# Start-up phase rebalanced: output-weight centring split between ScalarE and GpSimd, its PSUM scratch moved to banks 0 and 1, and the first two projections regrouped on TensorE

A Trainium2 kernel in raw Bass, reviewed for correctness before it was run.

## The reference

~~~python
import numpy as np
import jax
import jax.numpy as jnp
def _softmax(x, axis=-1):
    return jax.nn.softmax(x, axis=axis)
def _gelu(x):
    return jax.nn.gelu(x, approximate=True)
def _silu(x):
    return jax.nn.silu(x)
def _sigmoid(x):
    return jax.nn.sigmoid(x)
def _layernorm(x, axis=-1, eps=1e-05):
    m = jnp.mean(x, axis=axis, keepdims=True)
    v = jnp.var(x, axis=axis, keepdims=True)
    return (x - m) / jnp.sqrt(v + eps)
def _scatter_add(tgt, idx, src, axis=0):
    return tgt.at[idx].add(src)
def _segment_sum(src, seg, n):
    return jax.ops.segment_sum(src, seg, n)
kernel_name = 'mk_sandwich_d1_jaxref_r4_da72ca'
def setup_inputs(seed: int=0):
    np.random.seed(seed)
    _w = jnp.asarray
    def _L0_attn_setup():
        import jax, jax.numpy as jnp
        import numpy as np
        DIM = 256
        DIM_HEAD = 64
        HEADS = DIM // DIM_HEAD
        B, N = (2, 512)
        LN_EPS = 1e-05
        RMS_EPS = 1e-08
        def _rmsnorm(x, gamma):
            d = x.shape[-1]
            norm = jnp.linalg.norm(x, axis=-1, keepdims=True) * d ** (-0.5)
            return x / jnp.maximum(norm, RMS_EPS) * gamma
        def _layernorm(x, gamma, beta):
            mu = jnp.mean(x, axis=-1, keepdims=True)
            var = jnp.var(x, axis=-1, keepdims=True)
            return (x - mu) * jax.lax.rsqrt(var + LN_EPS) * gamma + beta
        key = jax.random.key(seed)
        ks = jax.random.split(key, 8)
        s = DIM ** (-0.5)
        return {'x': jax.random.normal(ks[0], (B, N, DIM), dtype=jnp.float32), 'ln_gamma': jnp.ones((DIM,), jnp.float32), 'ln_beta': jnp.zeros((DIM,), jnp.float32), 'q_gamma': jnp.ones((DIM_HEAD,), jnp.float32), 'k_gamma': jnp.ones((DIM_HEAD,), jnp.float32), 'w_q': jax.random.normal(ks[1], (DIM, DIM), jnp.float32) * s, 'w_k': jax.random.normal(ks[2], (DIM, DIM), jnp.float32) * s, 'w_v': jax.random.normal(ks[3], (DIM, DIM), jnp.float32) * s, 'w_o': jax.random.normal(ks[4], (DIM, DIM), jnp.float32) * s, 'b_o': jnp.zeros((DIM,), jnp.float32)}
    _L0_attn_in = _L0_attn_setup()
    def _L0_ffn_setup():
        import jax, jax.numpy as jnp
        import numpy as np
        B, S, H, E = (2, 2048, 256, 8)
        SCALE = 0.5
        key = jax.random.key(seed)
        k1, k2 = jax.random.split(key)
        x = jax.random.normal(k1, (B, S, H), dtype=jnp.float32)
        gate_w = jax.random.normal(k2, (E, H), dtype=jnp.float32) * 0.02
        coeff = SCALE * (1.0 + 0.05 * jnp.arange(E, dtype=jnp.float32))
        expert_w = coeff[:, None, None] * jnp.eye(H, dtype=jnp.float32)
        return {'x': x, 'gate_w': gate_w, 'expert_w': expert_w}
    _L0_ffn_in = _L0_ffn_setup()
    _d = {'L0_attn_x': _L0_attn_in['x'], 'L0_attn_ln_gamma': _L0_attn_in['ln_gamma'], 'L0_attn_ln_beta': _L0_attn_in['ln_beta'], 'L0_attn_q_gamma': _L0_attn_in['q_gamma'], 'L0_attn_k_gamma': _L0_attn_in['k_gamma'], 'L0_attn_w_q': _L0_attn_in['w_q'], 'L0_attn_w_k': _L0_attn_in['w_k'], 'L0_attn_w_v': _L0_attn_in['w_v'], 'L0_attn_w_o': _L0_attn_in['w_o'], 'L0_attn_b_o': _L0_attn_in['b_o'], 'L0_ffn_gate_w': _L0_ffn_in['gate_w'], 'L0_ffn_expert_w': _L0_ffn_in['expert_w']}
    _x0 = _d['L0_attn_x']
    _d['L0_attn_x'] = jax.random.normal(jax.random.fold_in(jax.random.key(seed), 1), (2, 2048, 256), dtype=_x0.dtype)
    del _x0
    return _d
def reference(L0_attn_x, L0_attn_ln_gamma, L0_attn_ln_beta, L0_attn_q_gamma, L0_attn_k_gamma, L0_attn_w_q, L0_attn_w_k, L0_attn_w_v, L0_attn_w_o, L0_attn_b_o, L0_ffn_gate_w, L0_ffn_expert_w):
    def _L0_attn_ref(x, ln_gamma, ln_beta, q_gamma, k_gamma, w_q, w_k, w_v, w_o, b_o):
        import jax, jax.numpy as jnp
        import numpy as np
        DIM = 256
        DIM_HEAD = 64
        HEADS = DIM // DIM_HEAD
        B, N = (2, 512)
        LN_EPS = 1e-05
        RMS_EPS = 1e-08
        def _rmsnorm(x, gamma):
            d = x.shape[-1]
            norm = jnp.linalg.norm(x, axis=-1, keepdims=True) * d ** (-0.5)
            return x / jnp.maximum(norm, RMS_EPS) * gamma
        def _layernorm(x, gamma, beta):
            mu = jnp.mean(x, axis=-1, keepdims=True)
            var = jnp.var(x, axis=-1, keepdims=True)
            return (x - mu) * jax.lax.rsqrt(var + LN_EPS) * gamma + beta
        h, dh = (HEADS, DIM_HEAD)
        xn = _layernorm(x, ln_gamma, ln_beta)
        def proj(w):
            y = xn @ w.T
            b, n, _ = y.shape
            return y.reshape(b, n, h, dh).transpose(0, 2, 1, 3)
        q = proj(w_q)
        k = proj(w_k)
        v = proj(w_v)
        qn = _rmsnorm(q, q_gamma) * dh ** (-0.5)
        kn = _rmsnorm(k, k_gamma)
        sim = jnp.einsum('bhid,bhjd->bhij', qn, kn)
        attn = jax.nn.softmax(sim, axis=-1)
        out = jnp.einsum('bhij,bhjd->bhid', attn, v)
        b, _, n, _ = out.shape
        out = out.transpose(0, 2, 1, 3).reshape(b, n, h * dh)
        return out @ w_o.T + b_o
    def _L0_ffn_ref(x, gate_w, expert_w):
        import jax, jax.numpy as jnp
        import numpy as np
        B, S, H, E = (2, 2048, 256, 8)
        SCALE = 0.5
        scores = jnp.einsum('bsh,eh->bse', x, gate_w)
        chosen = jnp.argmax(scores, axis=-1)
        onehot = jax.nn.one_hot(chosen, gate_w.shape[0], dtype=x.dtype)
        expert_out = jnp.einsum('bsh,efh->bsef', x, expert_w)
        return x + jnp.einsum('bsef,bse->bsf', expert_out, onehot)
    x = L0_attn_x
    x = x + _layernorm(_L0_attn_ref(_layernorm(x, axis=-1), L0_attn_ln_gamma, L0_attn_ln_beta, L0_attn_q_gamma, L0_attn_k_gamma, L0_attn_w_q, L0_attn_w_k, L0_attn_w_v, L0_attn_w_o, L0_attn_b_o), axis=-1)
    x = x + _layernorm(_L0_ffn_ref(_layernorm(x, axis=-1), L0_ffn_gate_w, L0_ffn_expert_w), axis=-1)
    return x
_drawn_inputs = setup_inputs
def setup_inputs(seed=0):
    import zlib
    import numpy as np
    out = dict(_drawn_inputs(seed))
    spreads = {'L0_attn_ln_gamma': (1.0, 0.2),
     'L0_attn_ln_beta': (0.0, 0.1),
     'L0_attn_q_gamma': (1.0, 0.2),
     'L0_attn_k_gamma': (1.0, 0.2),
     'L0_attn_b_o': (0.0, 0.1)}
    factors = {}
    for name, (base, spread) in spreads.items():
        noise = np.random.default_rng([zlib.crc32(name.encode()), seed]).standard_normal(out[name].shape)
        drawn = base * np.exp(spread * noise) if base else spread * noise
        out[name] = jnp.asarray(drawn.astype(out[name].dtype))
    for name, factor in factors.items():
        out[name] = (out[name] * factor).astype(out[name].dtype)
    return out
~~~

## The kernel before

This version passed the check below.

Parts that the change does not touch are left out, as marked.

~~~python
import math
from contextlib import ExitStack
import concourse.bass as bass
from concourse import mybir
def build(nc, x, wqkvT, woT, weT, wgT, ln_gamma, ln_beta, q_gamma, k_gamma, b_o, out):
    f32, f32r, u32 = mybir.dt.float32, mybir.dt.float32r, mybir.dt.uint32
    f16, bf16 = mybir.dt.float16, mybir.dt.bfloat16
    ALU, ACT, AX = mybir.AluOpType, mybir.ActivationFunctionType, mybir.AxisListType
    P = 128
    NB, N, D = x.shape
    DH = q_gamma.shape[0]
    H = D // DH
    KH = D // P
    NE = wgT.shape[1]
    NT = N // P
    TG = 4
    NG = NT // TG
    QB = 1024
    NQB = N // QB
    QT = QB // P
    BANK = 512
    STEPS = NQB * NT
    FIRST = 6
    LAG = 7
    OUT = 2
    NEF, NHI, NLO = 6, 7, 4
    VL = DH + 2
    VS = VL + DH
    LN_OPS = 2 * TG + 1
    LN_EPS, RMS_EPS = 1e-5, 1e-8
    KSCALE = 32.0
    QMAX = 512.0
    TOP = 10.5
    NTOK = NB * N
    RW = D + 3
    NPG = NTOK // P + NE - 1
    NSL = 2 * -(-NPG // 2)
    NPR = NSL // 2
    PASSES = [(0, 0, 4), (1, 0, 2), (1, 2, 3), (1, 3, 4)]
    GATE, PAGE = 5, 18
    MAGIC = 1.5 * 2.0 ** 23
    TIDS = NE + 9
    NOT, NU = 6, 4
    EARLY = (NT - NE + 1) // 2
    AHEAD = EARLY
    DG = D + NE
    NP = NT // 2
    with ExitStack() as ctx:
        def sb(name, shape, dt):
            return ctx.enter_context(nc.sbuf_tensor(name, shape, dt))
        def sem(name):
            return ctx.enter_context(nc.semaphore(name))
# ... lines 53 to 67 left out
        XT = NT - (NEF - 4) * QB // D
# ... lines 69 to 88 left out
        IN_K = 2 * H * N // 2 // (2 * RW)
# ... lines 90 to 137 left out
        MT = TG * max(gb - ga for _, ga, gb in PASSES)
# ... lines 139 to 141 left out
        LATE = NSL - 2 * EARLY
        MARKS = (len(PASSES) + 1) * NE
# ... lines 144 to 164 left out
        banks = ctx.enter_context(nc.psum_tensor("banks", [P, 8 * BANK], f32))
        def bank(i, n=1):
            return banks[:, i * BANK:(i + n) * BANK]
        ps_S = [bank(2 * i, 2) for i in range(3)]
# ... lines 169 to 172 left out
        ps_V = [bank(4)[:, 0:D], bank(5)[:, 0:D]]
        ps_VG = [bank(4)[:, 0:DG], bank(5)[:, 0:DG]]
        ps_TQ = bank(6).bitcast(f16)[:, 0:H * P]
        ps_TK = bank(7).bitcast(f16)[:, 0:H * P]
        ps_Y = [[bank(2 + i % 2 * 2 + t)[:, 0:DG] for t in range(2)] for i in range(NP)]
        ps_R = bank(6)[:, D:D + (MT + 1) * NE].rearrange("p (t e) -> p t e", e=NE)
        ps_TX = [bank(i).rearrange("p (k t c) -> p k t c", k=KH, t=2) for i in range(2)]
        ps_U = [bank(2 + i).rearrange("p (t c) -> p t c", t=2) for i in range(NU)]
        ps_T3 = [bank(i).rearrange("p (k t c) -> p k t c", k=KH, t=2) for i in range(2)]
        ps_WT = bank(6).rearrange("p (k n) -> p k n", k=KH)
        ps_BT = bank(7)[:, 0:KH]
        ps_WG = bank(7)[:, 16:16 + KH * NE].rearrange("p (k e) -> p k e", k=KH)
        ps_BG = bank(7)[0:3, 64:64 + NE]
        ps_BQ = bank(6, 2)[0:3, 0:3 * D]
        ps_sum = bank(4)[:, 0:3]
        ps_mT = [bank(i)[0:H, 2 * P:3 * P] for i in (0, 6)]
        ps_mB = [bank(i)[:, 3 * P:3 * P + H] for i in (0, 6)]
        ps_gm = bank(5)[:, 0:NE]
        WSLOTS = NT // 2 // KH
        raw_we = x_all[:, 0:KH * WSLOTS, :].rearrange("p (k e) d -> p k e d", k=KH)
        raw_q = q_T[:, :].bitcast(f32)
        raw_wqkv = raw_q[:, 0:KH * 3 * D].rearrange("p (k n) -> p k n", k=KH)
        raw_wo = raw_q[:, KH * 3 * D:KH * 4 * D].rearrange("p (k n) -> p k n", k=KH)
        raw_wg = sb("raw_wg", [P, KH, NE], f32)
        CQ, CESC, CV, CIV = (c_[:, i:i + 1] for i in range(4))
# ... lines 198 to 222 left out
        rows_d = nc.dram_tensor("rows_d", (NSL * P, RW), f32).ap()
# ... lines 224 to 241 left out
        ALL = H * STEPS
        END = 3
# ... lines 244 to 312 left out
        def _(pool):
# ... lines 314 to 360 left out
                pool.tensor_copy(x1_all[:, gi * TG:(gi + 1) * TG, D + 2].bitcast(u32), tid[:, (b * NG + gi) * TG:(b * NG + gi + 1) * TG]).then_inc(s_tid, 1)
            def scatter_tile(b, i):
                p, gb = [(p, gb) for p, (pb, ga, gb) in enumerate(PASSES) if pb == b and ga <= i // TG < gb][0]
                pool.wait_ge(s_pg, p * PAGE + PAGE)
                pool.wait_ge(s_xn, b * NT + i + 1)
                pool.wait_ge(s_tid, TIDS + b * NG + gb)
                pool.wait_ge(s_init, 16)
                pool.indirect_dma_start(out=rows_d, out_offset=bass.IndirectOffsetOnAxis(ap=rowat[:, b * NT + i:b * NT + i + 1], axis=0),
                                        in_=x1_all[:, i, :], in_offset=None).then_inc(s_sc, 16)
            pool.wait_ge(s_const, 1)
            for b in range(0, NB):
                for gi in range(0, NG):
                    for t in range(TG):
                        n = (b * NG + gi) * TG + t
                        qn = qk_n[t % 2][:, 0:D]
                        qv = qn.rearrange("p (h d) -> p h d", h=H)
                        pool.wait_ge(s_qkn, n + 1)
                        pool.tensor_tensor(qv, qv, spread(gq[:, :], 1, H), ALU.mult).then_inc(s_qg, 1)
                        pool.wait_ge(s_qg, n + 1)
                        if n > 0:
                            pool.wait_ge(s_qs, n)
                        pool.tensor_tensor(q_sq[:, :], qn, qn, ALU.mult).then_inc(s_q2, 1)
                        if n == 0:
                            pool.wait_ge(s_wh, KH + 2)
                            pool.tensor_tensor(wo_l[:, :, 0:D], raw_wo, wo_h[:, :, 0:D].bitcast(f32), ALU.subtract).then_inc(s_wf, 1)
                        if b:
                            scatter_tile(b - 1, n % NT)
# ... lines 388 to 409 left out
            for q in range(NPR):
                for t in range(tiles(q)):
                    pool.wait_ge(s_fin, 2 * q + t + 1)
                    pool.indirect_dma_start(out=out_rows, out_offset=bass.IndirectOffsetOnAxis(ap=rt[q][:, t, D + 2:D + 3].bitcast(u32), axis=0),
                                            in_=ot[q % NOT][:, t, :], in_offset=None, bounds_check=NTOK - 1, oob_is_err=False).then_inc(s_o[q % NOT], 16)
        @block.scalar
        def _(act):
            for col, src in ((gam, ln_gamma), (bet, ln_beta)):
                for k in range(KH):
                    act.dma_start(col[:, k:k + 1], src[k * P:(k + 1) * P].rearrange("(p o) -> p o", o=1)).then_inc(s_small, 16)
            act.wait_ge(s_ones, 1)
            act.activation(warm[:, :], ones[:, 0:1], ACT.Sqrt).then_inc(s_prepA, 1)
            def prepare():
                act.wait_ge(s_wq, 16)
                act.activation(sq[1].rearrange("p (k d) -> p k d", k=KH), raw_wqkv[:, :, 2 * D:3 * D], ACT.Square,
                               accum_out=part[:, 0:1]).then_inc(s_prepA, 1)
                act.wait_ge(s_small, 128)
                act.activation(sq[0][:, 0:KH], gam[:, :], ACT.Square, accum_out=part[:, 1:2]).then_inc(s_prepA, 1)
                act.activation(sq[0][:, KH:2 * KH], bet[:, :], ACT.Square, accum_out=part[:, 2:3]).then_inc(s_prepA, 1)
                for k in range(KH):
                    act.activation(wqkv_h[:, k, 0:3 * D], raw_wqkv[:, k, :], ACT.Copy, scale=gam[:, k:k + 1]).then_inc(s_wh, 1)
                act.wait_ge(s_wgc, 1)
                act.activation(wqkv_h[:, :, 3 * D:], raw_wg[:, :, :], ACT.Copy).then_inc(s_wh, 1)
                act.activation(ones3[:, :], ones[:, :], ACT.Copy).then_inc(s_bh, 1)
            def prepare_bias():
                act.wait_ge(s_bq, 1)
                act.activation(bq_hi, ps_BQ, ACT.Copy).then_inc(s_bh, 1)
                act.wait_ge(s_prep, 6)
                act.activation(tmp[7], tmp[6], ACT.Sqrt).then_inc(s_prepA, 1)
            def transposed_output_weights():
                act.wait_ge(s_woc, 3)
                act.activation(wo_h[:, :, 0:D], raw_wo, ACT.Copy).then_inc(s_wh, 1)
                act.wait_ge(s_WT, 1)
                act.activation(wo_T, ps_WT, ACT.Copy).then_inc(s_wt, 1)
                act.activation(bo_T, ps_BT, ACT.Copy).then_inc(s_wt, 1)
            def gate_of_output():
                act.wait_ge(s_WG, 1)
                act.activation(wo_h[:, :, D:], ps_WG, ACT.Copy).then_inc(s_wh, 1)
                act.activation(bo_hi[:, D:], ps_BG, ACT.Copy).then_inc(s_wh, 1)
                act.wait_ge(s_bc, 3)
                act.activation(bo_hi[:, 0:D], boc[:, :], ACT.Copy).then_inc(s_wh, 1)
            def high_rows(q):
                at = q % 2 * 2 * P
                act.wait_ge(s_TX, q + 1)
                if 2 * (q - 1) > 0:
                    act.wait_ge(s_U, 2 * (q - 1))
                act.activation(y_h[:, :, at:at + 2 * P].rearrange("p k (t c) -> p k t c", t=2), ps_TX[q % 2], ACT.Copy).then_inc(s_hh, 1)
            def u_squares(q):
                act.wait_ge(s_U, 2 * q + tiles(q))
                if q - 1 > 0:
                    act.wait_ge(s_ur, q - 1)
                for t in range(tiles(q)):
                    act.activation(dump[q % 2 * 2 + t], ps_U[q % NU][:, t, :], ACT.Square, accum_out=usum[:, q % 2, t:t + 1]).then_inc(s_us, 1)
            def u_root(q):
                if q - 1 > 0:
                    act.wait_ge(s_uk, q - 1)
                act.wait_ge(s_us, 2 * q + tiles(q))
                act.activation(usd[:, q % 2, :], usum[:, q % 2, :], ACT.Sqrt, bias=eps[:, 0:1], scale=1.0 / D).then_inc(s_ur, 1)
            def second_base(q):
                act.wait_ge(s_rt[q], 16)
# ... lines 470 to 473 left out
            for b in range(0, NB):
                def root(g):
                    act.wait_ge(s_eps, 2)
                    act.wait_ge(s_dve, g * LN_OPS + 2 * TG)
                    act.activation(sd[:, g % 3, :], mv[:, :, 1], ACT.Sqrt, bias=eps[:, 1:2], scale=1.0 + LN_EPS).then_inc(s_sd, 1)
                def high_y(g):
                    act.wait_ge(s_T, g + 1)
                    if (g - 1) * TG > 0:
                        act.wait_ge(s_P, (g - 1) * TG)
                    if g // NG * NP > 0:
                        act.wait_ge(s_Y, g // NG * NP)
                    act.activation(y_both[g % 2][0][:, :, :], ps_T, ACT.Copy).then_inc(s_yh, 1)
                def squares(n, at, t):
                    act.wait_ge(s_P, n + 1)
                    if n - 1 > 0:
                        act.wait_ge(s_ss, n - 1)
                    act.activation(sq[t % 2], ps_QK[t % 2], ACT.Square).then_inc(s_sq, 1)
                    act.activation(v_mm[:, at * H:(at + 1) * H, 0:DH], ps_V[t % 2].rearrange("p (h d) -> p h d", h=H),
                                   ACT.Copy, scale=CV).then_inc(s_vh, 1)
                    act.activation(x_gate[:, at, :], ps_VG[t % 2][:, D:], ACT.Copy,
                                   scale=sd[:, n // TG % 3, t:t + 1]).then_inc(s_vh, 1)
                def group_normal(g, gi, half):
                    act.wait_ge(s_nf, g - g // NG)
                    act.wait_ge(s_T, g)
                    for t in range(half * TG // 2, (half + 1) * TG // 2):
                        act.activation(xhat[:, t, :], x_all[:, gi * TG + t, :], ACT.Identity, bias=off[:, t:t + 1],
                                       scale=rs[:, t:t + 1]).then_inc(s_xh, 1)
# ... lines 501 to 505 left out
                def norms(n):
                    act.wait_ge(s_ss, n + 1)
                    act.activation(nr[:, :], ss[:, :], ACT.Sqrt, scale=1.0 / DH).then_inc(s_nr, 1)
                def high_qk(n, t):
                    qn, qs = qk_n[t % 2], qk_s[t % 2]
# ... lines 511 to 513 left out
                    hi = DH * swapped(n % NT)
                    act.activation(qs[:, :, hi:hi + DH], qn.rearrange("p (h d) -> p h d", d=DH), ACT.Copy).then_inc(s_hi, 1)
                def move_q(n, at):
                    if n == 0:
                        act.wait_ge(s_wf, 2)
                    act.wait_ge(s_T2, n + 1)
                    act.activation(q_T[:, :].rearrange("p (h n) -> p h n", h=H)[:, :, at * P:(at + 1) * P],
                                   ps_TQ.rearrange("p (h n) -> p h n", h=H), ACT.Copy).then_inc(s_qe, 1)
                def move_k(n, at):
                    act.wait_ge(s_T2, n + 1)
                    act.activation(k_T[:, swapped(at), :].rearrange("p (h n) -> p h n", h=H)[:, :, at * P:(at + 1) * P],
                                   ps_TK.rearrange("p (h n) -> p h n", h=H), ACT.Copy).then_inc(s_ke, 1)
                def root_of_largest():
                    act.wait_ge(s_mxB, b * NQB + 1)
                    act.activation(top[:, :], ps_mB[0], ACT.Sqrt).then_inc(s_mx, 1)
                def a_act(gi, first=False, last=False):
                    g = b * NG + gi
                    for t in range(TG):
                        n, at = g * TG + t, gi * TG + t
                        if first and t == 0:
                            root(g + 1)
                        squares(n, at, t)
                        if not (first and t < 1):
                            high_qk(n - 1, t - 1)
                        norms(n)
                        if t == 2 and gi + 2 < NG:
                            root(g + 2)
                        if n == 0:
                            transposed_output_weights()
                        if n == 1:
                            gate_of_output()
                        if t == 2 and not last:
                            high_y(g + 1)
                        if not (first and t < 2):
                            move_k(n - 2, at - 2)
                            move_q(n - 2, at - 2)
                        if t == 0 and not last:
                            if first:
                                group_normal(g + 1, gi + 1, 0)
                            group_normal(g + 1, gi + 1, 1)
                        if t == TG - 1 and gi + 2 < NG:
                            group_normal(g + 2, gi + 2, 0)
                        if t == 1 and last:
                            root_of_largest()
                if b == 0:
                    root(0)
                    prepare()
                    high_y(0)
                    prepare_bias()
                    act.wait_ge(s_const, 1)
                groups(a_act)
                end = b * NT + NT
                def exp_step(hh, h, k):
                    s = hh * STEPS + k
                    if s == b * ALL + 1:
                        act.wait_ge(s_ss, end)
                    if s == b * ALL or s == b * ALL + NT:
                        act.wait_ge(s_nb, 2 * (b * NQB + k // NT) + 2)
                    act.wait_ge(s_S, s + 1)
# ... lines 573 to 577 left out
                def round_step(j):
                    act.wait_ge(s_PV, j - NHI + 1)
                    act.wait_ge(s_E, j + 1)
                    act.activation(high[j % ALL % NHI], whole[j % ALL % NEF], ACT.Copy).then_inc(s_EhA, 1)
                def bias_of(h, qb):
                    return nbias[:, qb, h:h + 1]
# ... lines 584 to 671 left out
        def _(dve):
# ... lines 673 to 692 left out
            def prepare_bias():
                dve.wait_ge(s_id, 10)
                dve.wait_ge(s_bh, 2)
                dve.scalar_tensor_tensor(out=bq_rest, in0=bq_hi, scalar=lower[:, 0:1], in1=ps_BQ,
                                         op0=ALU.mult, op1=ALU.add).then_inc(s_b2, 1)
                dve.wait_ge(s_b2, 1)
                dve.tensor_copy(bq_hi, bq_rest).then_inc(s_b2, 1)
                dve.wait_ge(s_b2, 2)
                dve.scalar_tensor_tensor(out=bq3[0:3, 0:3 * D], in0=bq_hi, scalar=third[:, 0:1], in1=bq_rest,
                                         op0=ALU.mult, op1=ALU.add).then_inc(s_b2, 1)
            def constants():
                dve.tensor_tensor(gq[:, :], qg_row[:, :], kg_row[:, :], ALU.mult).then_inc(s_prep, 1)
                dve.wait_ge(s_prep, 7)
                dve.tensor_reduce(tmp[0], gq[:, :], AX.X, ALU.max, apply_absolute_value=True).then_inc(s_prep, 1)
                dve.wait_ge(s_prep, 8)
                dve.tensor_scalar(tmp[1], tmp[0], 1e-30, 1.0 / QMAX, ALU.max, ALU.mult).then_inc(s_prep, 1)
                dve.wait_ge(s_prep, 9)
                dve.reciprocal(tmp[2], tmp[1]).then_inc(s_prep, 1)
                dve.wait_ge(s_prepA, 5)
                dve.reciprocal(tmp[11], tmp[7]).then_inc(s_prep, 1)
                dve.wait_ge(s_prep, 11)
                dve.tensor_scalar(CQ.bitcast(u32), tmp[2].bitcast(u32), 0x7F800000, None, ALU.bitwise_and).then_inc(s_prep, 1)
                dve.tensor_scalar(CV.bitcast(u32), tmp[11].bitcast(u32), 0x7F800000, None, ALU.bitwise_and).then_inc(s_prep, 1)
                dve.wait_ge(s_prep, 13)
                dve.reciprocal(CIV, CV).then_inc(s_prep, 1)
                dve.reciprocal(tmp[3], CQ).then_inc(s_prep, 1)
                dve.wait_ge(s_prep, 15)
                dve.tensor_scalar(CESC, tmp[3], 1.0 / (KSCALE * math.sqrt(DH)), None, ALU.mult).then_inc(s_prep, 1)
                dve.wait_ge(s_prep, 16)
                dve.tensor_scalar(gq[:, :], gq[:, :], CQ, None, ALU.mult).then_inc(s_const, 1)
            def centre_output_weights():
                dve.wait_ge(s_wo, 16)
                dve.tensor_reduce(wosum[:, :], raw_wo, AX.X, ALU.add).then_inc(s_woc, 1)
                dve.wait_ge(s_woc, 1)
                dve.scalar_tensor_tensor(out=wosum[:, :], in0=wosum[:, :], scalar=1.0 / D, in1=CIV.to_broadcast([P, KH]),
                                         op0=ALU.mult, op1=ALU.mult).then_inc(s_woc, 1)
                dve.wait_ge(s_woc, 2)
                dve.scalar_tensor_tensor(out=raw_wo, in0=raw_wo, scalar=CIV, in1=spread(wosum[:, :], 2, D),
                                         op0=ALU.mult, op1=ALU.subtract).then_inc(s_woc, 1)
                dve.tensor_reduce(bsum[:, :], bo_row[:, :], AX.X, ALU.add).then_inc(s_bc, 1)
                dve.wait_ge(s_bc, 1)
                dve.tensor_scalar(bsum[:, :], bsum[:, :], 1.0 / D, None, ALU.mult).then_inc(s_bc, 1)
                dve.wait_ge(s_bc, 2)
                dve.tensor_scalar(boc[:, :], bo_row[:, :], bsum[:, 0:1], None, ALU.subtract).then_inc(s_bc, 1)
            def gate_of_output():
                dve.wait_ge(s_wh, KH + 4)
                dve.tensor_tensor(wo_l[:, :, D:], ps_WG, wo_h[:, :, D:].bitcast(f32), ALU.subtract).then_inc(s_wl, 1)
                dve.scalar_tensor_tensor(out=bo_rest[:, D:], in0=bo_hi[:, D:], scalar=lower[:, 0:1], in1=ps_BG,
                                         op0=ALU.mult, op1=ALU.add).then_inc(s_wl, 1)
                dve.wait_ge(s_wh, KH + 5)
                dve.scalar_tensor_tensor(out=bo_rest[:, 0:D], in0=bo_hi[:, 0:D], scalar=lower[:, 0:1], in1=boc[:, :],
                                         op0=ALU.mult, op1=ALU.add).then_inc(s_wl, 1)
                dve.wait_ge(s_wl, 3)
                dve.tensor_copy(bo_hi, bo_rest).then_inc(s_wl, 1)
                dve.wait_ge(s_wl, 4)
                dve.scalar_tensor_tensor(out=bo3[0:3, :], in0=bo_hi, scalar=third[:, 0:1], in1=bo_rest,
                                         op0=ALU.mult, op1=ALU.add).then_inc(s_wl, 1)
            def low_rows(q):
                at = q % 2 * 2 * P
                dve.wait_ge(s_hh, q + 1)
                dve.tensor_tensor(y_l[:, :, at:at + 2 * P].rearrange("p k (t c) -> p k t c", t=2), ps_TX[q % 2],
                                  y_h[:, :, at:at + 2 * P].rearrange("p k (t c) -> p k t c", t=2).bitcast(f32), ALU.subtract).then_inc(s_hl, 1)
            def base(q):
                dve.wait_ge(s_rt[q], 16)
# ... lines 757 to 784 left out
            for b in range(0, NB):
# ... lines 786 to 825 left out
                def normal_qk(n, t):
# ... lines 827 to 838 left out
                    dve.tensor_tensor(qk_n[t % 2].rearrange("p (h d) -> p h d", d=DH),
                                      ps_QK[t % 2].rearrange("p (h d) -> p h d", d=DH),
                                      spread(rn[:, :], 2, DH), ALU.mult).then_inc(s_qkn, 1)
                def low_qk(n, at, t):
                    dve.wait_ge(s_hi, n + 1)
# ... lines 844 to 846 left out
                    dve.tensor_tensor(qs[:, :, lo:lo + DH], qk_n[t % 2].rearrange("p (h d) -> p h d", d=DH),
                                      qs[:, :, hi:hi + DH], ALU.subtract).then_inc(s_lo, 1)
                    dve.wait_ge(s_q2, n + 1)
                    dve.tensor_reduce(qn2[:, at:at + 1, :].rearrange("p o h -> p (o h)"),
                                      q_sq[:, :].rearrange("p (h d) -> p h d", d=DH), AX.X, ALU.add).then_inc(s_qs, 1)
                def expert_mean(w):
                    e, k = w // KH, w % KH
                    dve.wait_ge(s_wI, w + 1)
                    dve.tensor_reduce(wesum[:, w:w + 1], raw_we[:, k, e % WSLOTS, :], AX.X, ALU.add).then_inc(s_wm, 1)
                    dve.wait_ge(s_wm, 2 * w + 1)
                    dve.tensor_scalar(wmean[:, w:w + 1], wesum[:, w:w + 1], -1.0 / D, None, ALU.mult).then_inc(s_wm, 1)
                def low_expert(w):
                    e, k = w // KH, w % KH
                    cols = slice(e * D, (e + 1) * D)
                    dve.wait_ge(s_weh, w + 1)
                    dve.scalar_tensor_tensor(out=we_l[:, k, cols], in0=raw_we[:, k, e % WSLOTS, :], scalar=wmean[:, w:w + 1],
                                             in1=we_h[:, k, cols].bitcast(f32), op0=ALU.add, op1=ALU.subtract).then_inc(s_wl2, 1)
                def a_dve(gi, first=False, last=False):
                    g = b * NG + gi
                    for t in range(TG):
                        n, at = g * TG + t, gi * TG + t
                        if first and t == 0:
                            whole_group_stats(g + 1, gi + 1)
                        sums(n, at, t)
                        if first and t == 0:
                            normal_factors(g + 1)
                        if t < 2 and gi + 2 < NG:
                            group_stats(g + 2, gi + 2, t)
                        if t == 1 and gi + 2 < NG:
                            group_aggregates(g + 2)
                        normal_qk(n, t)
# ... lines 878 to 909 left out
                def root_of_largest(qb):
                    dve.wait_ge(s_root, 9 * b + 1)
                    dve.tensor_scalar(root2[:, :].bitcast(u32), top[:, :].bitcast(u32), 0.5, 532487680.0, ALU.mult, ALU.add).then_inc(s_root, 1)
                    for i in range(2):
# ... lines 914 to 919 left out
                        if i == 0:
                            dve.wait_ge(s_root, 9 * b + 5)
                            dve.tensor_scalar(root2[:, :], root2[:, :], 0.5, None, ALU.mult).then_inc(s_root, 1)
                def bias(qb):
                    c = b * NQB + qb
                    if qb == 0:
                        dve.wait_ge(s_mx, b + 1)
                        dve.tensor_scalar(nbias[:, 0, :], top[:, :], -KSCALE * math.sqrt(DH), None, ALU.mult).then_inc(s_nb, 1)
                    else:
                        dve.wait_ge(s_root, 9 * b + 9)
                        dve.tensor_scalar(nbias[:, 1, :], root2[:, :], -KSCALE * math.sqrt(DH) / 2, None, ALU.mult).then_inc(s_nb, 1)
                    dve.wait_ge(s_nb, 2 * c + 1)
                    dve.tensor_scalar(nbias[:, qb, :], nbias[:, qb, :], CESC, TOP, ALU.mult, ALU.add).then_inc(s_nb, 1)
                def move_q(n, at):
                    dve.wait_ge(s_T2, n + 1)
                    dve.tensor_copy(q_T[:, :].rearrange("p (h n) -> p h n", h=H)[:, :, at * P:(at + 1) * P],
                                    ps_TQ.rearrange("p (h n) -> p h n", h=H)).then_inc(s_qe, 1)
                if b == 0:
                    whole_group_stats(0, 0)
                    group_normal(0, 0)
                    prepare()
                    low_y(0)
                if b == 0:
                    prepare_bias()
                    constants()
                    centre_output_weights()
                    dve.wait_ge(s_ones, 2 + 2 * H + 1)
                groups(a_dve)
                end = b * NT + NT
                low_qk(end - 1, NT - 1, NT - 1)
                move_q(end - 2, NT - 2)
                largest(1)
                move_q(end - 1, NT - 1)
                largest_diagonal(1)
                def parts(hh, h, k):
# ... lines 955 to 964 left out
                    else:
                        dve.wait_ge(s_cast[s % ALL % NHI], 16 * slot_casts(s))
                    dve.tensor_tensor(low[s % ALL % NLO], whole[s % ALL % NEF], high[s % ALL % NHI], ALU.subtract).then_inc(s_El, 1)
                def first_pages():
                    dve.tensor_tensor(fcmp[:, :, :], spread(chunk_id[:, 0:2 * EARLY], 2, NE),
                                      spread(inc[0:1, 1, :], 1, 2 * EARLY), ALU.is_ge).then_inc(s_fir, 1)
                    dve.wait_ge(s_fir, 1)
                    dve.tensor_reduce(fnew[:, :], fcmp[:, :, :], AX.X, ALU.add).then_inc(s_fir, 1)
# ... lines 973 to 1186 left out
        def _(pe):
            def products(dst, terms):
                n = len(terms)
                for i, (l, r) in enumerate(terms):
                    ins = pe.matmul(dst, l, r, start=(i == 0), stop=(i == n - 1))
                return ins
            def prepare():
                pe.wait_ge(s_ones, 1)
                pe.wait_ge(s_small, 128)
                products(ps_gm, [(ones[:, :], raw_wg[:, k, :]) for k in range(KH)]).then_inc(s_prepP, 1)
                pe.wait_ge(s_prepA, 4)
                pe.matmul(ps_sum, ones[:, :], part[:, 0:3], start=True, stop=True).then_inc(s_prepP, 1)
            def bias_rows():
                pe.wait_ge(s_wq, 16)
                for c0, c1 in ((0, 2 * D), (2 * D, 3 * D)):
                    ins = products(ps_BQ[:, c0:c1], [(spread(bet[:, k], 1, 3), raw_wqkv[:, k, c0:c1]) for k in range(KH)])
                ins.then_inc(s_bq, 1)
            def transposed_output_weights():
                pe.wait_ge(s_b2, 3)
                pe.wait_ge(s_woc, 3)
                for n in range(KH):
                    for k in range(KH):
                        pe.transpose(ps_WT[:, n, k * P:(k + 1) * P], raw_wo[:, k, n * P:(n + 1) * P], ident[:, :])
                pe.wait_ge(s_bc, 3)
                for n in range(KH):
                    ins = pe.matmul(ps_BT[:, n:n + 1], boc[0:1, n * P:(n + 1) * P], ones[0:1, 0:1], start=True, stop=True)
                ins.then_inc(s_WT, 1)
            def gate_of_output():
                pe.wait_ge(s_wt, 2)
# ... lines 1216 to 1218 left out
                ins.then_inc(s_WG, 1)
            def transpose_group(g, done):
                for k in range(KH):
                    for t in range(TG):
                        ins = pe.transpose(ps_T[:, k, t * P:(t + 1) * P], xhat[:, t, k * P:(k + 1) * P], ident[:, :])
                ins.then_inc(done, 1)
            def three(t, w_h, w_l, c0, c1, a_h=y_h, a_l=y_l):
                tok = slice(t * P, (t + 1) * P)
                return [(a[:, k, tok], w[:, k, c0:c1]) for a, w in ((a_h, w_h), (a_l, w_h), (a_h, w_l)) for k in range(KH)]
            def project(n, t):
                if n - 1 > 0:
                    pe.wait_ge(s_qkn, n - 1)
                if n - 1 > 0:
                    pe.wait_ge(s_vl, n - 1)
                y = y_both[n // TG % 2]
                terms = three(t % TG, wqkv_h, wqkv_l, 0, 2 * D, *y)
                for i, (l, r) in enumerate(terms):
                    pe.matmul(ps_QK[t % 2], l, r, start=i == 0, stop=False)
                if n == 0:
                    pe.wait_ge(s_b2, 3)
                pe.matmul(ps_QK[t % 2], ones3[:, :], bq3[:, 0:2 * D], start=False, stop=True)
                if n // NT * NT > 0:
                    pe.wait_ge(s_gs, n // NT * NT)
                products(ps_VG[t % 2], three(t % TG, wqkv_h, wqkv_l, 2 * D, 3 * D + NE, *y) + [(ones3[:, :], bq3[:, 2 * D:])]).then_inc(s_P, 1)
            def transpose_qk(n, t):
                qs = qk_s[t % 2]
                pe.wait_ge(s_lo, n + 1)
                if (sum(pb < b for pb, _, _ in PASSES) - 1) * PAGE + 2 > 0:
                    pe.wait_ge(s_pg, (sum(pb < b for pb, _, _ in PASSES) - 1) * PAGE + 2)
                if n > 0:
                    pe.wait_ge(s_qe, n)
                if n > 0:
                    pe.wait_ge(s_ke, n)
# ... lines 1252 to 1270 left out
            def offsets(q):
                return nc.values_load_multi_w_load_instructions(
                    eoff[0:1, 2 * q:min(2 * (q + AHEAD), NPG)], [mybir.EngineType.PE], min_val=0, max_val=(NE - 1) * D,
                    skip_runtime_bounds_check_because="the table is masked to (NE - 1) * D where it is made")[1]
            def expert(q, first):
                pe.wait_ge(s_hl, q + 1)
                if q < NU:
# ... lines 1278 to 1284 left out
            for b in range(0, NB):
                def group_T(g):
                    pe.wait_ge(s_xh, g * TG + TG)
                    if g > 0:
                        pe.wait_ge(s_ys, g)
                    transpose_group(g, s_T)
                def a_pe(gi, first=False, last=False):
                    g = b * NG + gi
                    for t in range(TG):
                        n = g * TG + t
                        if t < TG - 1 or not last:
                            if t == TG - 1:
                                pe.wait_ge(s_ys, g + 2)
                            project(n + 1, t + 1)
                        if n == 0:
                            gate_of_output()
                        if t == 1 and not last:
                            group_T(g + 1)
                        if t == 1 and first and b:
                            keep_running(12)
                        if n == 1:
                            pe.wait_ge(s_wl, 2)
                        if last and t == 0:
                            largest_T(0)
                        if last and t == 1:
                            largest_everywhere(0)
                        if not (first and t < 1) and not (last and t == TG - 1):
                            transpose_qk(n - 1, t - 1)
                def largest_T(qb):
                    c = b * NQB + qb
                    pe.wait_ge(s_mxD, 3 * c + 1)
                    pe.transpose(ps_mT[qb], qmx[:, :], ident[:, :]).then_inc(s_mxT, 1)
                def largest_everywhere(qb):
                    c = b * NQB + qb
                    pe.wait_ge(s_mxD, 3 * c + 3)
                    pe.matmul(ps_mB[qb], ones[0:H, :], qmD[:, :], start=True, stop=True).then_inc(s_mxB, 1)
                if b * H * STEPS > 0:
                    pe.wait_ge(s_E, b * H * STEPS)
                if b == 0:
                    prepare()
                    pe.wait_ge(s_id, 4)
                    group_T(0)
                    bias_rows()
                    pe.wait_ge(s_prep, 3)
                    pe.wait_ge(s_wgc, 1)
                    pe.wait_ge(s_ws, KH)
                    pe.wait_ge(s_wf, 1)
                pe.wait_ge(s_ys, b * NG + 1)
                if b * NT - 2 > 0:
                    pe.wait_ge(s_gs, b * NT - 2)
                project(b * NT, 0)
                for p, (pb, ga, gb) in enumerate(PASSES):
                    if pb == b - 1 and gb == NG:
                        ranks(p)
                if b == 0:
                    transposed_output_weights()
                groups(a_pe)
                end = b * NT + NT
                def free_bank(s):
                    if s - 2 > 0:
                        pe.wait_ge(s_E, s - 2)
                    if s % ALL < NT and s % TG == 0:
                        pe.wait_ge(s_kc[s % NT // TG], (b + 1) * 32)
                def score_half(s, c, cross, start):
                    h, qb, j = s // STEPS % H, s % STEPS // NT, s % NT
# ... lines 1350 to 1526 left out
def kernel(**inputs):
# ... lines 1528 to 1547 left out
    args = [nc.dram_tensor(n, a.shape, mybir.dt.from_np(a.dtype), kind="ExternalInput").ap() for n, a in arrays.items()]
    x = arrays["x"]
    out = nc.dram_tensor("out", x.shape, mybir.dt.from_np(x.dtype), kind="ExternalOutput").ap()
# ... lines 1551 to 1553 left out
~~~

## The change

The change shortens the start-up of the first batch. The row sums of `raw_wo` and `bo_row` move from VectorE to ScalarE through `accum_out`, and the scaling and centring move to GpSimd, so VectorE reaches the first projections sooner. TensorE runs the main products of token tile 0 and `project_qk(1, 1)` before it waits for the bias rows, then transposes the output weights in the banks that `ps_T` leaves free after group 0. The statistics of group 1 are taken earlier, and ScalarE waits for `s_const` only where `CV` is first used.

~~~diff
--- before.py
+++ after.py
@@ -178,12 +178,12 @@
         ps_R = bank(6)[:, D:D + (MT + 1) * NE].rearrange("p (t e) -> p t e", e=NE)
         ps_TX = [bank(i).rearrange("p (k t c) -> p k t c", k=KH, t=2) for i in range(2)]
         ps_U = [bank(2 + i).rearrange("p (t c) -> p t c", t=2) for i in range(NU)]
         ps_T3 = [bank(i).rearrange("p (k t c) -> p k t c", k=KH, t=2) for i in range(2)]
-        ps_WT = bank(6).rearrange("p (k n) -> p k n", k=KH)
-        ps_BT = bank(7)[:, 0:KH]
-        ps_WG = bank(7)[:, 16:16 + KH * NE].rearrange("p (k e) -> p k e", k=KH)
-        ps_BG = bank(7)[0:3, 64:64 + NE]
+        ps_WT = bank(0).rearrange("p (k n) -> p k n", k=KH)
+        ps_BT = bank(1)[:, 0:KH]
+        ps_WG = bank(1)[:, 16:16 + KH * NE].rearrange("p (k e) -> p k e", k=KH)
+        ps_BG = bank(1)[0:3, 64:64 + NE]
         ps_BQ = bank(6, 2)[0:3, 0:3 * D]
         ps_sum = bank(4)[:, 0:3]
         ps_mT = [bank(i)[0:H, 2 * P:3 * P] for i in (0, 6)]
         ps_mB = [bank(i)[:, 3 * P:3 * P + H] for i in (0, 6)]
@@ -366,8 +366,21 @@
                 pool.wait_ge(s_tid, TIDS + b * NG + gb)
                 pool.wait_ge(s_init, 16)
                 pool.indirect_dma_start(out=rows_d, out_offset=bass.IndirectOffsetOnAxis(ap=rowat[:, b * NT + i:b * NT + i + 1], axis=0),
                                         in_=x1_all[:, i, :], in_offset=None).then_inc(s_sc, 16)
+            def centre_output_weights():
+                pool.wait_ge(s_bc, 1)
+                pool.tensor_scalar(bsum[:, :], bsum[:, :], 1.0 / D, None, ALU.mult).then_inc(s_bc, 1)
+                pool.wait_ge(s_bc, 2)
+                pool.tensor_scalar(boc[:, :], bo_row[:, :], bsum[:, 0:1], None, ALU.subtract).then_inc(s_bc, 1)
+                pool.wait_ge(s_prep, 14)
+                pool.wait_ge(s_woc, KH)
+                pool.tensor_scalar(wosum[:, :], wosum[:, :], CIV, 1.0 / D, ALU.mult, ALU.mult).then_inc(s_woc, 1)
+                pool.wait_ge(s_woc, KH + 1)
+                for k in range(KH):
+                    pool.tensor_scalar(raw_wo[:, k, :], raw_wo[:, k, :], CIV, wosum[:, k:k + 1], ALU.mult, ALU.subtract).then_inc(s_woc, 1)
+            pool.wait_ge(s_small, 128)
+            centre_output_weights()
             pool.wait_ge(s_const, 1)
             for b in range(0, NB):
                 for gi in range(0, NG):
                     for t in range(TG):
@@ -431,14 +444,19 @@
                 act.wait_ge(s_wgc, 1)
                 act.activation(wqkv_h[:, :, 3 * D:], raw_wg[:, :, :], ACT.Copy).then_inc(s_wh, 1)
                 act.activation(ones3[:, :], ones[:, :], ACT.Copy).then_inc(s_bh, 1)
             def prepare_bias():
+                act.wait_ge(s_prep, 6)
+                act.activation(tmp[7], tmp[6], ACT.Sqrt).then_inc(s_prepA, 1)
                 act.wait_ge(s_bq, 1)
                 act.activation(bq_hi, ps_BQ, ACT.Copy).then_inc(s_bh, 1)
-                act.wait_ge(s_prep, 6)
-                act.activation(tmp[7], tmp[6], ACT.Sqrt).then_inc(s_prepA, 1)
+            def output_weight_sums():
+                act.wait_ge(s_wo, 16)
+                for k in range(KH):
+                    act.activation(sq[1][:, k * D:(k + 1) * D], raw_wo[:, k, :], ACT.Copy, accum_out=wosum[:, k:k + 1]).then_inc(s_woc, 1)
+                act.activation(sq[0][0:3, 0:D], bo_row[:, :], ACT.Copy, accum_out=bsum[:, :]).then_inc(s_bc, 1)
             def transposed_output_weights():
-                act.wait_ge(s_woc, 3)
+                act.wait_ge(s_woc, 2 * KH + 1)
                 act.activation(wo_h[:, :, 0:D], raw_wo, ACT.Copy).then_inc(s_wh, 1)
                 act.wait_ge(s_WT, 1)
                 act.activation(wo_T, ps_WT, ACT.Copy).then_inc(s_wt, 1)
                 act.activation(bo_T, ps_BT, ACT.Copy).then_inc(s_wt, 1)
@@ -487,8 +505,10 @@
                     act.wait_ge(s_P, n + 1)
                     if n - 1 > 0:
                         act.wait_ge(s_ss, n - 1)
                     act.activation(sq[t % 2], ps_QK[t % 2], ACT.Square).then_inc(s_sq, 1)
+                    if n == 0:
+                        act.wait_ge(s_const, 1)
                     act.activation(v_mm[:, at * H:(at + 1) * H, 0:DH], ps_V[t % 2].rearrange("p (h d) -> p h d", h=H),
                                    ACT.Copy, scale=CV).then_inc(s_vh, 1)
                     act.activation(x_gate[:, at, :], ps_VG[t % 2][:, D:], ACT.Copy,
                                    scale=sd[:, n // TG % 3, t:t + 1]).then_inc(s_vh, 1)
@@ -537,10 +557,8 @@
                             high_qk(n - 1, t - 1)
                         norms(n)
                         if t == 2 and gi + 2 < NG:
                             root(g + 2)
-                        if n == 0:
-                            transposed_output_weights()
                         if n == 1:
                             gate_of_output()
                         if t == 2 and not last:
                             high_y(g + 1)
@@ -550,8 +568,10 @@
                         if t == 0 and not last:
                             if first:
                                 group_normal(g + 1, gi + 1, 0)
                             group_normal(g + 1, gi + 1, 1)
+                        if n == 0:
+                            transposed_output_weights()
                         if t == TG - 1 and gi + 2 < NG:
                             group_normal(g + 2, gi + 2, 0)
                         if t == 1 and last:
                             root_of_largest()
@@ -559,9 +579,9 @@
                     root(0)
                     prepare()
                     high_y(0)
                     prepare_bias()
-                    act.wait_ge(s_const, 1)
+                    output_weight_sums()
                 groups(a_act)
                 end = b * NT + NT
                 def exp_step(hh, h, k):
                     s = hh * STEPS + k
@@ -719,22 +739,8 @@
                 dve.wait_ge(s_prep, 15)
                 dve.tensor_scalar(CESC, tmp[3], 1.0 / (KSCALE * math.sqrt(DH)), None, ALU.mult).then_inc(s_prep, 1)
                 dve.wait_ge(s_prep, 16)
                 dve.tensor_scalar(gq[:, :], gq[:, :], CQ, None, ALU.mult).then_inc(s_const, 1)
-            def centre_output_weights():
-                dve.wait_ge(s_wo, 16)
-                dve.tensor_reduce(wosum[:, :], raw_wo, AX.X, ALU.add).then_inc(s_woc, 1)
-                dve.wait_ge(s_woc, 1)
-                dve.scalar_tensor_tensor(out=wosum[:, :], in0=wosum[:, :], scalar=1.0 / D, in1=CIV.to_broadcast([P, KH]),
-                                         op0=ALU.mult, op1=ALU.mult).then_inc(s_woc, 1)
-                dve.wait_ge(s_woc, 2)
-                dve.scalar_tensor_tensor(out=raw_wo, in0=raw_wo, scalar=CIV, in1=spread(wosum[:, :], 2, D),
-                                         op0=ALU.mult, op1=ALU.subtract).then_inc(s_woc, 1)
-                dve.tensor_reduce(bsum[:, :], bo_row[:, :], AX.X, ALU.add).then_inc(s_bc, 1)
-                dve.wait_ge(s_bc, 1)
-                dve.tensor_scalar(bsum[:, :], bsum[:, :], 1.0 / D, None, ALU.mult).then_inc(s_bc, 1)
-                dve.wait_ge(s_bc, 2)
-                dve.tensor_scalar(boc[:, :], bo_row[:, :], bsum[:, 0:1], None, ALU.subtract).then_inc(s_bc, 1)
             def gate_of_output():
                 dve.wait_ge(s_wh, KH + 4)
                 dve.tensor_tensor(wo_l[:, :, D:], ps_WG, wo_h[:, :, D:].bitcast(f32), ALU.subtract).then_inc(s_wl, 1)
                 dve.scalar_tensor_tensor(out=bo_rest[:, D:], in0=bo_hi[:, D:], scalar=lower[:, 0:1], in1=ps_BG,
@@ -864,9 +870,9 @@
                 def a_dve(gi, first=False, last=False):
                     g = b * NG + gi
                     for t in range(TG):
                         n, at = g * TG + t, gi * TG + t
-                        if first and t == 0:
+                        if first and t == 0 and b:
                             whole_group_stats(g + 1, gi + 1)
                         sums(n, at, t)
                         if first and t == 0:
                             normal_factors(g + 1)
@@ -938,12 +944,12 @@
                     whole_group_stats(0, 0)
                     group_normal(0, 0)
                     prepare()
                     low_y(0)
+                    whole_group_stats(1, 1)
                 if b == 0:
                     prepare_bias()
                     constants()
-                    centre_output_weights()
                     dve.wait_ge(s_ones, 2 + 2 * H + 1)
                 groups(a_dve)
                 end = b * NT + NT
                 low_qk(end - 1, NT - 1, NT - 1)
@@ -1201,10 +1207,10 @@
                 for c0, c1 in ((0, 2 * D), (2 * D, 3 * D)):
                     ins = products(ps_BQ[:, c0:c1], [(spread(bet[:, k], 1, 3), raw_wqkv[:, k, c0:c1]) for k in range(KH)])
                 ins.then_inc(s_bq, 1)
             def transposed_output_weights():
-                pe.wait_ge(s_b2, 3)
-                pe.wait_ge(s_woc, 3)
+                pe.wait_ge(s_ys, 1)
+                pe.wait_ge(s_woc, 2 * KH + 1)
                 for n in range(KH):
                     for k in range(KH):
                         pe.transpose(ps_WT[:, n, k * P:(k + 1) * P], raw_wo[:, k, n * P:(n + 1) * P], ident[:, :])
                 pe.wait_ge(s_bc, 3)
@@ -1224,23 +1230,39 @@
                 ins.then_inc(done, 1)
             def three(t, w_h, w_l, c0, c1, a_h=y_h, a_l=y_l):
                 tok = slice(t * P, (t + 1) * P)
                 return [(a[:, k, tok], w[:, k, c0:c1]) for a, w in ((a_h, w_h), (a_l, w_h), (a_h, w_l)) for k in range(KH)]
-            def project(n, t):
+            def project_qk(n, t):
                 if n - 1 > 0:
                     pe.wait_ge(s_qkn, n - 1)
                 if n - 1 > 0:
                     pe.wait_ge(s_vl, n - 1)
-                y = y_both[n // TG % 2]
-                terms = three(t % TG, wqkv_h, wqkv_l, 0, 2 * D, *y)
-                for i, (l, r) in enumerate(terms):
+                for i, (l, r) in enumerate(three(t % TG, wqkv_h, wqkv_l, 0, 2 * D, *y_both[n // TG % 2])):
                     pe.matmul(ps_QK[t % 2], l, r, start=i == 0, stop=False)
-                if n == 0:
-                    pe.wait_ge(s_b2, 3)
+            def bias_qk(t):
                 pe.matmul(ps_QK[t % 2], ones3[:, :], bq3[:, 0:2 * D], start=False, stop=True)
+            def project_v(n, t):
                 if n // NT * NT > 0:
                     pe.wait_ge(s_gs, n // NT * NT)
-                products(ps_VG[t % 2], three(t % TG, wqkv_h, wqkv_l, 2 * D, 3 * D + NE, *y) + [(ones3[:, :], bq3[:, 2 * D:])]).then_inc(s_P, 1)
+                for i, (l, r) in enumerate(three(t % TG, wqkv_h, wqkv_l, 2 * D, 3 * D + NE, *y_both[n // TG % 2])):
+                    pe.matmul(ps_VG[t % 2], l, r, start=i == 0, stop=False)
+            def bias_v(t):
+                pe.matmul(ps_VG[t % 2], ones3[:, :], bq3[:, 2 * D:], start=False, stop=True).then_inc(s_P, 1)
+            def project(n, t):
+                project_qk(n, t)
+                bias_qk(t)
+                project_v(n, t)
+                bias_v(t)
+            def project_first_two():
+                project_qk(0, 0)
+                project_v(0, 0)
+                project_qk(1, 1)
+                pe.wait_ge(s_b2, 3)
+                bias_qk(0)
+                bias_v(0)
+                bias_qk(1)
+                project_v(1, 1)
+                bias_v(1)
             def transpose_qk(n, t):
                 qs = qk_s[t % 2]
                 pe.wait_ge(s_lo, n + 1)
                 if (sum(pb < b for pb, _, _ in PASSES) - 1) * PAGE + 2 > 0:
@@ -1294,23 +1316,27 @@
                         n = g * TG + t
                         if t < TG - 1 or not last:
                             if t == TG - 1:
                                 pe.wait_ge(s_ys, g + 2)
-                            project(n + 1, t + 1)
+                            if n:
+                                project(n + 1, t + 1)
                         if n == 0:
+                            transposed_output_weights()
+                        if n == 1:
                             gate_of_output()
-                        if t == 1 and not last:
+                        if t == 1 and not last and n != 1:
                             group_T(g + 1)
                         if t == 1 and first and b:
                             keep_running(12)
-                        if n == 1:
-                            pe.wait_ge(s_wl, 2)
                         if last and t == 0:
                             largest_T(0)
                         if last and t == 1:
                             largest_everywhere(0)
                         if not (first and t < 1) and not (last and t == TG - 1):
                             transpose_qk(n - 1, t - 1)
+                        if n == 1:
+                            pe.wait_ge(s_wl, 2)
+                            group_T(1)
                 def largest_T(qb):
                     c = b * NQB + qb
                     pe.wait_ge(s_mxD, 3 * c + 1)
                     pe.transpose(ps_mT[qb], qmx[:, :], ident[:, :]).then_inc(s_mxT, 1)
@@ -1331,14 +1357,15 @@
                     pe.wait_ge(s_wf, 1)
                 pe.wait_ge(s_ys, b * NG + 1)
                 if b * NT - 2 > 0:
                     pe.wait_ge(s_gs, b * NT - 2)
-                project(b * NT, 0)
+                if b:
+                    project(b * NT, 0)
+                else:
+                    project_first_two()
                 for p, (pb, ga, gb) in enumerate(PASSES):
                     if pb == b - 1 and gb == NG:
                         ranks(p)
-                if b == 0:
-                    transposed_output_weights()
                 groups(a_pe)
                 end = b * NT + NT
                 def free_bank(s):
                     if s - 2 > 0:
~~~

## The check

The check is the build for the chip, then a run in the instruction-level simulator with its race detector on. The run must end, and the outputs must be finite and agree with the reference within bounds. The ways it can end:

A. it passes
B. a data race: two accesses to the same memory (SBUF, PSUM or DRAM) that nothing orders, a PSUM bank conflict among them
C. a semaphore race: a wait that different increments can meet, or an increment or clear that is not ordered with a wait and can change what the wait sees
D. deadlock or hang: instructions wait on each other for ever, whether the build finds the cycle, the simulator stops, or the run times out
E. NaN or inf turns up in an output or on the way
F. wrong values: finite, but they differ from the reference by more than the check allows
G. a read of memory that was never written or still holds another tile's data, or an access out of bounds
H. the build refuses the kernel: no space, an operand or instruction that the hardware rules do not allow, or a check of the builder such as low-precision accumulation
I. the chip stops the program with an error

## The review, before the run

**PSUM banks 0 and 1.** `ps_WT`, `ps_BT`, `ps_WG` and `ps_BG` now appear to share banks with `ps_T`; its definition is left out, but the other views leave it banks 0 and 1.
- Group 0 must be consumed first. `pe.wait_ge(s_ys, 1)` follows `low_y(0)`, which must follow `high_y(0)`.
- The gate products overwrite bank 1 only after `pe.wait_ge(s_wt, 2)`, so ScalarE has read `ps_WT` and `ps_BT`.
- `group_T(1)` now follows `pe.wait_ge(s_wl, 2)`. VectorE raises `s_wl` only after `s_wh >= KH + 4`, so both ScalarE reads and both VectorE reads of `ps_WG` and `ps_BG` are over.
- Banks 6 and 7: `transpose_qk(0)` no longer waits for `s_wl`. The only earlier user left there is `ps_BQ`, and `s_b2 >= 3` in `project_first_two` closes it.
- Bank 4: `project_v(0, 0)` now runs before the `s_b2` wait. The earlier `pe.wait_ge(s_prep, 3)` is what must cover the reads of `ps_sum`; the reading code is left out.

**Accumulation.** The three open groups lie in separate banks: `ps_QK[0]`, `ps_VG[0]` and `ps_QK[1]`. Each has one `start` and ends with its bias matmul. `s_P` becomes 1 after `bias_v(0)` and 2 after `bias_v(1)`. `if n:` skips only the projection of tile 1, which is already done; batch 1 has n >= 16.

**Counts.**
- `s_woc`: two from ScalarE, one for `wosum`, two for `raw_wo`. That is 5 = `2 * KH + 1`.
- `s_bc`: one from ScalarE, two from GpSimd. That is 3.
- `s_prep`: `CIV` is the 14th increment (7 to 11, then `CQ` 12, `CV` 13, `CIV` 14).
- `s_wh`: 3 after `prepare`, 4 after `wo_h`, 6 after the two gate copies. This matches `KH + 2` and `KH + 4`.
- GpSimd cannot satisfy its own `s_woc >= KH` wait, since its increments come later.

**Deadlock.** ScalarE's swapped `s_prep >= 6` is met inside VectorE's `prepare`, before VectorE waits for `s_bh`. GpSimd's centring needs only ScalarE sums and VectorE constants. The TensorE gate now follows `project(2, 2)`, which needs `s_qkn` and `s_vl` of 1, both from tile 0. `group_T(1)` now depends on VectorE's `gate_of_output`. That would close a cycle only if VectorE called it after `low_y(1)`. The call is in lines left out; tile 1 is the natural place, matching ScalarE.

**Data hazards.** `raw_wo` lies in `q_T`. `move_q(0)` waits for `s_wf >= 2`, and ScalarE has passed `s_WT`, so all readers are done. GpSimd writes `raw_wo` only after ScalarE's sums. `boc` reaches VectorE through `s_bc`, then `s_wh`. `whole_group_stats(1, 1)` overwrites `mv` after root 0, as before. `v_mm` reads `CV` behind the new `s_const` wait.

**Least trusted place.** `output_weight_sums` dumps into `sq[0][0:3, 0:D]`, then `squares(0)` writes all of `sq[0]`. Both are ScalarE writes. The wait before the second is `s_P >= 1`, and no chain to it passes through `s_bc`; `root(1)` waits on `s_dve`, which does not help. For `sq[1]`, `s_woc >= 5` does order it before `squares(1)`. No reader wants the dumped values, and the VectorE read waits for `s_sq`, so results are right if ScalarE writes in queue order. PSUM notes in the Trainium skill call ScalarE's queue strict FIFO. A detector demanding completion between same-engine writes would object. Elsewhere the code gives consecutive dumps separate columns, so this risk is real.

**Numerics and operands.** `x * CIV - sum * CIV / D` is the old formula. Both pointer scalars should be fp32, so they share a dtype, as VectorE requires of a pair. `accum_out` on a Copy and pointer scalars on GpSimd look ordinary.

Chances: A 0.52, B 0.29, C 0.02, D 0.06, E 0.01, F 0.03, G 0.02, H 0.04, I 0.01.

Forecast: A

## The result

The version failed with a data race.

~~~text
RaceCondition: Single-core race (core 0)
WRITE(e_f) without proper synchronization with prior op WRITE(e_f) which is Activation instruction #19, but this WRITE is only synchronized with Activation instructions through #16.
Prior Instruction I-1516 : ACT Activation out=[dt.float32@e_f_set+1024:[[4096, 3], [1, 256]], dt.float32@bsum_set:[[1, 3], [1, 1]]] in=[dt.float32@e_f_set+512:[[4096, 3], [1, 256]], 0, 1, 0] func=ActivationFunctionType.Copy  update:S[s_bc]++1
Current Instruction I-1521 : ACT Activation wait:S[s_P]>=1 out=[dt.float32@e_f_set+1024:[[4096, 128], [1, 512]]] in=[dt.float32@banks_set+1024:[[4096, 128], [1, 512]], 0, 1, 0] func=ActivationFunctionType.Square  update:S[s_sq]++1
~~~

## The repair

A later version passed the same check. Against the failing version:

~~~diff
--- before.py
+++ after.py
@@ -499,18 +499,22 @@
                     if (g - 1) * TG > 0:
                         act.wait_ge(s_P, (g - 1) * TG)
                     if g // NG * NP > 0:
                         act.wait_ge(s_Y, g // NG * NP)
                     act.activation(y_both[g % 2][0][:, :, :], ps_T, ACT.Copy).then_inc(s_yh, 1)
                 def squares(n, at, t):
                     act.wait_ge(s_P, n + 1)
                     if n - 1 > 0:
                         act.wait_ge(s_ss, n - 1)
+                    if n == 0:
+                        act.wait_ge(s_bc, 1)
+                    if n == 1:
+                        act.wait_ge(s_woc, KH)
                     act.activation(sq[t % 2], ps_QK[t % 2], ACT.Square).then_inc(s_sq, 1)
                     if n == 0:
                         act.wait_ge(s_const, 1)
                     act.activation(v_mm[:, at * H:(at + 1) * H, 0:DH], ps_V[t % 2].rearrange("p (h d) -> p h d", h=H),
                                    ACT.Copy, scale=CV).then_inc(s_vh, 1)
                     act.activation(x_gate[:, at, :], ps_VG[t % 2][:, D:], ACT.Copy,
                                    scale=sd[:, n // TG % 3, t:t + 1]).then_inc(s_vh, 1)
                 def group_normal(g, gi, half):
                     act.wait_ge(s_nf, g - g // NG)
~~~

## Why

**The fault.** The change added `output_weight_sums()` to ScalarE. Its last instruction is `act.activation(sq[0][0:3, 0:D], bo_row[:, :], ACT.Copy, accum_out=bsum[:, :]).then_inc(s_bc, 1)`. Only `bsum` is wanted; the copy into `sq[0]` is a dump. The first trip of `squares`, with n = 0, then runs `act.activation(sq[t % 2], ps_QK[t % 2], ACT.Square)` with t = 0, so it writes all of `sq[0]`. The message shows both: the Copy writes `e_f` from offset 1024, 3 partitions by 256 columns; the Square writes from the same offset, 128 by 512. The overlap is 3 by 256 elements.

Both instructions run on ScalarE, and the detector does not count program order on that engine as completion. It asks for a semaphore path from the end of the first write to the start of the second.

**The arithmetic of "#19" and "#16".** Count ScalarE's DMAs and activations in code order, with KH = 2:
- 1 to 4: the loads of `gam` and `bet`.
- 5: `warm`. 6: `root(0)`.
- 7 to 9: the three Squares of `prepare`. 10 and 11: `wqkv_h` per `k`. 12: the gate columns. 13: `ones3`.
- 14: `high_y(0)`. 15: `tmp[7]`. 16: `bq_hi`.
- 17 and 18: the two dumps into `sq[1]`. 19: the dump into `sq[0]`.

This counting rule is inferred, but it gives both of the tool's numbers.

The wait before the Square is `act.wait_ge(s_P, n + 1)`, that is `s_P >= 1`. The first `s_P` increment comes from `bias_v(0)`, which follows `pe.wait_ge(s_b2, 3)`. VectorE raises `s_b2` only after `dve.wait_ge(s_bh, 2)`, and the second `s_bh` increment comes from `bq_hi`, number 16. So `s_P >= 1` proves completion through 16 and says nothing of 17 to 19.

The instruction in between, `root(1)`, waits on `s_dve`, which also does not lead to `s_bc`. The moved `s_const` wait stands after the Square. In its old place it would not have helped either: `constants()` waits on ScalarE only through `s_prepA >= 5`, whose fifth increment is number 15.

The earlier version had no such dump so late: its start-up dumps into `sq`, in `prepare`, come before `bq_hi`, so the same chain covered them. VectorE computed `bsum` with `tensor_reduce`.

**The repair.** By the code, the line that removes the report is `if n == 0: act.wait_ge(s_bc, 1)`. GpSimd's two `s_bc` increments come after its own `pool.wait_ge(s_bc, 1)`, so the first increment can come only from the dump. The wait therefore means that number 19 has finished. It cannot hang, because the dump stands earlier in the same queue. It is a real ordering of the two writes, not a way round the check.

The other pair, `if n == 1: act.wait_ge(s_woc, KH)`, guards `sq[1]` against dumps 17 and 18. By the code that order was already there. At n = 0 ScalarE runs `transposed_output_weights()`, whose `act.wait_ge(s_woc, 2 * KH + 1)` needs all five increments, two of them from those dumps, and it stands before `squares` with n = 1. Dropping the pair should therefore still pass; that is not run.

**Not settled.** The failing run stopped at this report, so it shows nothing of what came later in that version. The later version's pass closes the rest only with both waits in place. Whether the numbers would have come out right without the wait is not shown.

## On a chip

Probably no harm, since no instruction wants the dumped values and the only damage would be a dump landing after the Square; the Trainium skill's page "PSUM — Partial Sum Buffer" calls ScalarE's queue strict FIFO. Nothing shown measures two ScalarE writes to the same SBUF bytes with no wait between them, so the chip's behaviour stays open.

## The review in hindsight

The review named the very pair of writes, the wait `s_P >= 1` and the missing chain through `s_bc`, and then chose A with 0.52 against 0.29 for B.

The step that went wrong is the weighing. The remark "results are right if ScalarE writes in queue order", backed by the strict FIFO note, is not shown false, but it argues about values, while the check runs a race detector. The review itself wrote that a detector demanding completion would object, and left open whether this one does.

The code points to one that does: engines wait on their own increments in many places, though the two named here guard reads of what was written. ScalarE's `u_root` has `act.wait_ge(s_us, 2 * q + tiles(q))` on a semaphore that ScalarE's `u_squares` raises, and VectorE's `prepare_bias` has `dve.wait_ge(s_b2, 1)` right after its own `s_b2` increment. The Trainium skill's page "VectorE: DVE Perf Modes" also reports a ScalarE accumulator output read stale by the next instruction on the same engine. Having found no chain, and having noted that neighbouring dumps keep to separate columns, the review had good grounds to put B above A.

Its finding that `s_woc >= 5` orders `sq[1]` agrees with the code, which makes the repair's second wait look redundant.

## What to carry to other kernels

When a reduction moves to an instruction with `accum_out`, its main output is a real write, even if nobody reads it. Find the next write to that scratch and look for a semaphore path from the dump's completion to it, on the same engine too. In this check, program order on one engine did not count as that path. If the only wait in between comes from a chain that starts at an earlier instruction, add a wait on the dump's own increment, and see that no other increment can meet that wait.
